# A change to a kernel

A Trainium2 kernel in raw Bass. Each change is traced through the code before it is run; then its result is given, and at the end why.

## The inputs

The reference program's inputs, by name, type and shape:

~~~text
x: float32 [64, 128, 512]
ctx_2048: float32 [64, 128, 512]
mask_BxS2_bk0: bool [64, 128]
L0_ffn_G: float32 [512, 8]
L0_ffn_gate_w: float32 [8, 64, 512]
L0_ffn_up_w: float32 [8, 64, 512]
L0_ffn_down_w: float32 [8, 512, 64]
L0_ffn_lora_A: float32 [8, 16, 512]
L0_ffn_lora_B: float32 [8, 512, 16]
~~~

## The kernel

This version passes the check below. Parts that the changes do not touch are left out, as marked.

~~~python
from contextlib import ExitStack
import numpy as np
import concourse.bass as bass
from concourse import mybir
F32 = mybir.dt.float32
F32R = mybir.dt.float32r
BF16 = mybir.dt.bfloat16
I32 = mybir.dt.int32
U32 = mybir.dt.uint32
U8 = mybir.dt.uint8
ALU = mybir.AluOpType
ACT = mybir.ActivationFunctionType
AX = mybir.AxisListType
B, S, D = 64, 128, 512
P = 128
KD = D // P
E, FE, R = 8, 64, 16
TOK = B * S
EPS = 1e-5
BIG = 1e30
SCALE = 1.0 / np.sqrt(float(D))
TB = 4
NB = B // TB
# ... lines 24 to 29 left out
XW, SHIFT, RSTD, W1, ROW1, W2, ROW2, TOKEN = 520, 512, 513, 514, 515, 516, 517, 518
ZW = D + XW
# ... lines 32 to 55 left out
RX, RC, RE = 11, 6, 16
assert RC % 2 == 0
CG, CT = D, D + E
CW = CT + KD * (S + E)
RO, RS = 9, 12
RI = RO + RS
IDENT, BEFORE, BASE, ROW0, LAST0, IOTA, NEXT, PART, SIGN, LOW, IDS, STRIPS, PACK = np.cumsum(
    [0, P, P, 2 * E, 2 * E, 2 * E, E, SEG, 1, 1, 1, TB, 2 * E]).tolist()
NCONST = PACK + len(GROUPS)
def xattn_moe(nc, x, cc, mask, wg, dn, g, consts, out):
    with ExitStack() as stack:
        def sb_of(held, name, shape, dt=F32):
            return held.enter_context(nc.sbuf_tensor(name, [P] + shape, dt))
        def sb(name, shape, dt=F32):
# ... lines 70 to 74 left out
        bank0, bank1, bank2, bank3 = (bank(f"bank{i}") for i in range(4))
        rd_ps = [stack.enter_context(nc.psum_tensor(f"rd{i}", [P, 1024], F32)) for i in range(2)]
        RD, RG = 256, 768
        xT_ps, sc_ps, pT_ps, rt_ps = bank0, bank1, bank2, bank3
# ... lines 79 to 85 left out
        g_strip, g_parts = sb("g_strip", [KD, GP]), sb("g_parts", [S])
        const_sb = sb("const_sb", [NCONST])
        ident = const_sb[:, IDENT:IDENT + P]
        before, after, ones, tile_of = sb("before", [P], BF16), sb("after", [P], BF16), sb("ones", [P], BF16), sb("tile_of", [B], BF16)
        base = sb("base", [2 * E], BF16)
        nhalf = sb("nhalf", [2, TB])
        pad, zeros = sb("pad", [ZW]), sb("zeros", [S])
# ... lines 93 to 99 left out
        counts, filled, n_blocks = sb("counts", [2, E], I32), sb("filled", [2, E], I32), sb("n_blocks", [2, E], I32)
        left_i, total127, filled128 = sb("left_i", [2, E], I32), sb("total127", [2, E]), sb("filled128", [2, E])
# ... lines 102 to 105 left out
        lanes, skip = sb("lanes", [2, COVER - KA], BF16), sb("skip", [2, COVER - KA], I32)
        expert, table, first_row = sb("expert", [2]), sb("table", [4]), sb("first_row", [2, NQ], I32)
        packed = sb("packed", [2, len(GROUPS)], I32)
        with ExitStack() as sweep:
            dn_hi = sb_of(sweep, "dn_hi", [2, D])
            x_sb = sb_of(sweep, "x_sb", [RX, D + E])
            cc_sb = sb_of(sweep, "cc_sb", [RC, CW])
            mask_sb, any_sb = sb_of(sweep, "mask_sb", [S], U8), sb_of(sweep, "any_sb", [1])
            bias, valid = sb_of(sweep, "bias", [S + E], BF16), sb_of(sweep, "valid", [B])
# ... lines 115 to 118 left out
            std1 = sb_of(sweep, "std1", [2, TB])
            xn, xnT = sb_of(sweep, "xn", [2, D]), sb_of(sweep, "xnT", [2, KD, P])
            masked, rowmin = sb_of(sweep, "masked", [2, S]), sb_of(sweep, "rowmin", [2, 1])
            prob, rowsum, rinv = sb_of(sweep, "prob", [2, S]), sb_of(sweep, "rowsum", [2, 1]), sb_of(sweep, "rinv", [2, 1])
            pT = sb_of(sweep, "pT", [2, S])
            xe = sb_of(sweep, "xe", [RE, XW])
# ... lines 125 to 135 left out
        x_loaded = [sem(f"x_loaded{i}") for i in range(RX)]
# ... lines 137 to 143 left out
        xT_done, xnT_ready, scores_done = map(sem, ("xT_done", "xnT_ready", "scores_done"))
# ... lines 145 to 148 left out
        strips_done, strips_ready, prod_done, prod_ready, part_ready = map(
            sem, ("strips_done", "strips_ready", "prod_done", "prod_ready", "part_ready"))
# ... lines 151 to 153 left out
        lsum_ready, linv_ready, count_done, place_ready, row_ready, token_ready, weight_ready = map(
            sem, ("lsum_ready", "linv_ready", "count_done", "place_ready", "row_ready", "token_ready", "weight_ready"))
        x1_scattered = [sem(f"x1_scattered{i}") for i in range(RE // TB)]
# ... lines 157 to 166 left out
        def dn_part(i):
            return (dn_a, dn_b)[i % 2][:, i // 2, 0:D]
# ... lines 169 to 177 left out
        def in_sweep(t, stage):
            return 0 <= t - stage < B
# ... lines 180 to 187 left out
        def _(sp):
            def load_x(n):
                if n >= RX:
                    sp.wait_ge(x1_ready, n - RX + 1)
                sp.dma_start(x_sb[:, n % RX, 0:D], x[n]).then_inc(x_loaded[n % RX], 16)
# ... lines 193 to 213 left out
            for n in range(5, B):
# ... lines 215 to 221 left out
                if n % 6 == 4 and (n - 10) // 6 in range(E):
# ... lines 223 to 225 left out
                    sp.dma_start(x1_rows[at:at + P, :], pad[:, D:ZW]).then_inc(padded[0], 16)
# ... lines 227 to 229 left out
            def load_block(q):
                k, at = divmod(q, NQ)
# ... lines 232 to 234 left out
                if k == 0:
                    sp.dma_start(rows_of(q)[:, D:ZW], x1_rows[bass.ds(first, P), :]).then_inc(row_loaded[q % RI], 16)
                else:
                    sp.dma_start(rows_of(q), z_rows[bass.ds(first, P), :]).then_inc(row_loaded[q % RI], 16)
            def scattered(batches):
                for i in range(RE // TB):
                    sp.wait_ge(x1_scattered[i], all_left(batches, i, RE // TB) * TB)
# ... lines 242 to 247 left out
            for q in range(2 * NQ):
# ... lines 249 to 253 left out
                if q == KA:
                    sp.wait_ge(tabT_ready, 2)
                    scattered(NB)
# ... lines 257 to 264 left out
        def _(pe):
# ... lines 266 to 272 left out
            def by_feature(n, k, width):
                at = CT + k * (S + E)
                return cc_sb[:, n % RC, at:at + width]
            def scores(n):
                pe.wait_ge(xnT_ready, n + 1)
                pe.wait_ge(cc_loaded[n % RC], 16 * (n // RC + 1))
                if n >= 1:
                    pe.wait_ge(masked_ready, n)
                    pe.wait_ge(part_ready, n)
# ... lines 282 to 284 left out
                pe.matmul(sc_ps[:, 0:S + E], tile_of[:, n:n + 1].broadcast_to([P, S]), bias[:], start=True, stop=False)
                for k in range(KD):
                    if k == KD // 2 and n >= 1:
                        turn_prob(n - 1)
                    mm = pe.matmul(sc_ps[:, 0:S + E], xnT[:, n % 2, k, :], by_feature(n, k, S + E), start=False, stop=(k == KD - 1))
                mm.then_inc(scores_done, 1)
            def strips_by_g(i):
# ... lines 292 to 297 left out
                for k in range(0, KD, 2):
                    for j in range(4):
                        mm = pe.matmul(rd_ps[0][j * GP:(j + 1) * GP, STRIP:STRIP + S], g_strip[:, k + j % 2, :], by_feature(2 * i + j // 2, k + j % 2, S),
                                       start=(k == 0), stop=(k == KD - 2))
                mm.then_inc(strips_done, 1)
            def context_by_g(i):
                pe.wait_ge(strips_ready, i + 1)
                pe.matmul(rd_ps[0][:, PROD:PROD + 2 * E], g_parts[:], const_sb[:, STRIPS:STRIPS + 2 * E], start=True, stop=True).then_inc(prod_done, 1)
# ... lines 306 to 311 left out
            def turn_prob(n):
# ... lines 313 to 315 left out
                pe.transpose(pT_ps[:, 0:S], prob[:, n % 2, :], ident).then_inc(pT_done, 1)
# ... lines 317 to 350 left out
            def turn_table(i):
                (lo, hi), (first, last) = blocks_of(i), groups_of(i)
                pe.wait_ge(table_ready, 2 * i + 2)
                for k in range(4):
                    what = const_sb[:, PACK + first:PACK + last] if k < 2 else ident[:, lo:hi]
# ... lines 356 to 367 left out
            for t in range(SWEEP):
                if in_sweep(t, 1):
# ... lines 370 to 374 left out
                if in_sweep(t, 2) and t % 2 == 0:
                    context_by_g((t - 2) // 2)
                if in_sweep(t, 0):
                    turn_x(t)
                if in_sweep(t, 2):
                    readout(t - 2)
                if in_sweep(t, 1) and t % 2 == 1:
                    strips_by_g((t - 1) // 2)
                if in_sweep(t, 7) and (t - 7) % TB == 0:
# ... lines 384 to 400 left out
            def expert_at(q):
                k, at = divmod(q, NQ)
# ... lines 403 to 422 left out
            def down(q, at):
# ... lines 424 to 428 left out
                pe.matmul(y_ps[j][:], ggT_a[:, j, :], a_flat[:, bass.ds(at, D)], start=True, stop=False)
                pe.matmul(y_ps[j][:], ggT_b[:, j, :], b_flat[:, bass.ds(at, D)], start=False, stop=True).then_inc(y_done, 1)
# ... lines 431 to 433 left out
            for t in range(TICKS):
                turn, into, gated, back = (in_tick(t, i) for i in range(4))
                if t == 1:
                    pe.wait_ge(part_ready, B)
# ... lines 438 to 451 left out
                if t == RANKED:
                    rank(NB - 1)
                if t == SHARED:
                    total(NB)
# ... lines 456 to 462 left out
        def _(act):
            def keep_xT(n):
                act.wait_ge(xT_done, n + 1)
                if n >= 2:
                    act.wait_ge(scores_done, n - 1)
                act.copy(xnT[:, n % 2, :, :], xT_ps[:].rearrange("p (k s) -> p k s", k=KD)).then_inc(xnT_ready, 1)
            def keep_pT(n):
# ... lines 470 to 472 left out
                act.activation(pT[:, n % 2, :], pT_ps[:, 0:S], ACT.Copy, scale=valid[:, n:n + 1]).then_inc(pT_ready, 1)
            def keep_strips(i):
# ... lines 475 to 477 left out
                act.copy(g_parts[:], rd_ps[0][:, STRIP:STRIP + S]).then_inc(strips_ready, 1)
            def keep_prod(i):
                slot = 2 * i % RC
                act.wait_ge(prod_done, i + 1)
                act.copy(cc_sb[:, slot:slot + 2, CG:CT], rd_ps[0][:, PROD:PROD + 2 * E].rearrange("p (n e) -> p n e", n=2)).then_inc(prod_ready, 1)
            def normalise_x(n):
                m, b = divmod(n, TB)
                if m < 2:
                    act.wait_ge(early_step, 5 * early_group(n) + 5)
                else:
                    act.wait_ge(x_norm_ready, 2 * (m - 1))
                if n >= 2:
                    act.wait_ge(xT_done, n - 1)
                act.activation(xn[:, n % 2, :], x_sb[:, n % RX, 0:D], ACT.Identity, scale=norm[:, m % 2, 0, b, 1:2],
                               bias=norm[:, m % 2, 0, b, 0:1]).then_inc(xn_ready, 1)
            def down_hi(i):
                act.wait_ge(dn_loaded, 16 * (i + 1))
                if i >= 2:
                    act.wait_ge(dn_ready, i - 1)
                act.activation(dn_hi[:, i % 2, :].bitcast(F32R), dn_part(i).bitcast(F32), ACT.Copy, scale=const_sb[:, SIGN:SIGN + 1]).then_inc(dn_hi_ready, 1)
            def down_left(i):
                act.wait_ge(dn_hi_ready, i + 1)
                act.activation(dn_part(i).bitcast(F32), dn_part(i).bitcast(F32), ACT.Copy, scale=const_sb[:, LOW:LOW + 1]).then_inc(dn_low_left, 1)
            def softmax_exp(n):
                act.wait_ge(masked_ready, n + 1)
                if n >= 2:
                    act.wait_ge(pT_done, n - 1)
# ... lines 505 to 510 stand in the diff
                act.activation(lexp[:], lexp[:], ACT.Exp).then_inc(lexp_ready, 1)
            act.dma_start(mask_sb[0:B, :], mask).then_inc(mask_loaded, 16)
            act.dma_start(const_sb[:], consts).then_inc(const_loaded, 16)
            act.dma_start(g_sb[:], g).then_inc(g_loaded, 16)
            act.wait_ge(const_loaded, 16)
            act.copy(tile_of[:], ident[:, 0:B]).then_inc(before_ready, 1)
            act.copy(before[:], const_sb[:, BEFORE:BEFORE + P]).then_inc(before_ready, 1)
            act.copy(base[:], const_sb[:, BASE:BASE + 2 * E]).then_inc(before_ready, 1)
            normalise_x(0)
            act.wait_ge(valid_done, 1)
            act.copy(valid[:], rt_ps[:, 0:B]).then_inc(valid_ready, 1)
            act.wait_ge(valid_ready, 1)
            for t in range(SWEEP):
                if in_sweep(t, 2) and t % 2 == 0:
                    keep_strips((t - 2) // 2)
                if in_sweep(t, 2):
                    keep_pT(t - 2)
                if in_sweep(t, 2) and t % 2 == 0:
                    keep_prod((t - 2) // 2)
                if t + 2 in SUMS_AT:
# ... lines 531 to 536 stand in the diff
                    softmax_exp(t - 1)
                if in_sweep(t, -1):
                    normalise_x(t + 1)
                if in_sweep(t, 8) and (t - 8) % TB == 0:
                    router_exp((t - 8) // TB)
            def normalise(q):
                row = rows_of(q)
                act.wait_ge(row_loaded[q % RI], 16 * (q // RI + 1))
                act.activation(row[:, 0:D], row[:, D:2 * D], ACT.Identity, scale=row[:, D + RSTD:D + RSTD + 1],
                               bias=row[:, D + SHIFT:D + SHIFT + 1]).then_inc(h_ready, 1)
            def keep_hT(q):
                act.wait_ge(hT_done, q + 1)
                if q >= 2:
                    act.wait_ge(gu_done, q - 1)
                act.copy(hT[:, q % 2, :, :], hT_ps[q % 2][:].rearrange("p (k s) -> p k s", k=KD)).then_inc(hT_ready, 1)
            def half_tanh(q):
                act.wait_ge(gu_done, q + 1)
                if q >= 2:
                    act.wait_ge(t1_ready, q - 1)
                act.activation(th[:, q % 2, :], gu_ps[q % 2][:, 0:FE], ACT.Tanh, scale=0.5).then_inc(th_ready, 1)
            def gated_hi(q):
                act.wait_ge(ggT_done, q + 1)
                if q >= 2:
                    act.wait_ge(y_done, q - 1)
                act.copy(ggT_a[0:KG, q % 2, :], gT_ps[0:KG, 0:P]).then_inc(hi_ready, 1)
            normalise(0)
            normalise(1)
            for t in range(TICKS):
# ... lines 565 to 573 left out
                if t == SHARED - 1:
                    router_exp(NB - 1)
        @block.vector
        def _(dve):
            def early_stats(n):
                dve.wait_ge(x_loaded[n % RX], 16 * (n // RX + 1))
                if n >= 2:
                    dve.wait_ge(mv1_ready, n - 1)
                dve.bn_stats(st1[:, n % 2, :], x_sb[:, n % RX, 0:D]).then_inc(st1_done, 1)
# ... lines 583 to 585 left out
            def stats_x(n):
                m, b = divmod(n, TB)
                dve.wait_ge(x_loaded[n % RX], 16 * (n // RX + 1))
                if m >= 4 and b == 0:
                    dve.wait_ge(moment, MOMENTS * (m - 3))
                dve.bn_stats(stats[:, (m - 1) % 2, 0, b, :], x_sb[:, n % RX, 0:D]).then_inc(x_stats, 1)
            def kinds(j):
                return slice(0 if j + 1 < NB else 1, 2)
            def moment_sums(j):
                of = stats[:, j % 2, kinds(j), :, :]
                if j + 1 < NB:
# ... lines 597 to 600 left out
                else:
                    dve.wait_ge(norm_step, 3 * (j - 1))
                    dve.wait_ge(x_norm_ready, 2 * min(j - 1, NB - 2))
                dve.tensor_tensor(apart[:, kinds(j), :], of[:, :, :, 1], of[:, :, :, 4], ALU.subtract).then_inc(moment, 1)
                dve.tensor_tensor(means[:, kinds(j), :], of[:, :, :, 1], of[:, :, :, 4], ALU.add).then_inc(moment, 1)
                dve.tensor_tensor(sums[:, kinds(j), :], of[:, :, :, 2], of[:, :, :, 5], ALU.add).then_inc(moment, 1)
            def moment_square(j):
                dve.wait_ge(moment, MOMENTS * (j - 1) + 1)
                dve.scalar_tensor_tensor(out=apart[:, kinds(j), :], in0=apart[:, kinds(j), :], scalar=D / 4.0, in1=apart[:, kinds(j), :],
                                         op0=ALU.mult, op1=ALU.mult).then_inc(moment, 1)
            def moment_add(j):
                dve.wait_ge(moment, MOMENTS * (j - 1) + 4)
                dve.tensor_tensor(sums[:, kinds(j), :], sums[:, kinds(j), :], apart[:, kinds(j), :], ALU.add).then_inc(moment, 1)
            def moment_var(j):
                dve.wait_ge(moment, MOMENTS * (j - 1) + 5)
                dve.tensor_scalar(var[:, kinds(j), :], sums[:, kinds(j), :], 1.0 / D, EPS, ALU.mult, ALU.add).then_inc(moment, 1)
            def x_norm(m):
                dve.wait_ge(x_scale_ready, m - 1)
                dve.wait_ge(moment, MOMENTS * (m - 1))
                dve.wait_ge(part_ready, TB * (m - 1))
                dve.scalar_tensor_tensor(out=norm[:, m % 2, 0, :, 0], in0=means[:, 0, :], scalar=-0.5, in1=norm[:, m % 2, 0, :, 1],
                                         op0=ALU.mult, op1=ALU.mult).then_inc(x_norm_ready, 1)
                dve.tensor_tensor(std1[:, m % 2, :], var[:, 0, :], norm[:, m % 2, 0, :, 1], ALU.mult).then_inc(x_norm_ready, 1)
            def mask_rows():
                dve.wait_ge(mask_loaded, 16)
                dve.tensor_reduce(any_sb[0:B, :], mask_sb[0:B, :], AX.X, ALU.max).then_inc(any_ready, 1)
                dve.memset(bias[:], 0.0).then_inc(bias_ready, 1)
                dve.wait_ge(any_ready, 1)
                dve.wait_ge(bias_ready, 1)
                dve.tensor_scalar(bias[0:B, 0:S], mask_sb[0:B, :], any_sb[0:B, :], BIG, ALU.subtract, ALU.mult).then_inc(bias_ready, 1)
            def mask_scores(n):
                dve.wait_ge(scores_done, n + 1)
                if n >= 2:
# ... lines 634 to 642 stand in the diff
                    dve.wait_ge(x1_ready, n - 1)
                dve.reciprocal(rinv[:, n % 2, :], rowsum[:, n % 2, :]).then_inc(rinv_ready, 1)
            def add_readout(n):
                m, b = divmod(n, TB)
                dve.wait_ge(rinv_ready, n + 1)
                dve.wait_ge(readout_done, n + 1)
                if n >= RE and b == 0:
                    slots = RE // TB
                    dve.wait_ge(x1_scattered[m % slots], 16 * TB * (m // slots))
                dve.wait_ge(part_ready, n + 1)
                dve.scalar_tensor_tensor(out=xe[:, n % RE, 0:D + E], in0=rd_ps[n % 2][:, RD:RG + E], scalar=rinv[:, n % 2, :], in1=x_sb[:, n % RX, :],
                                         op0=ALU.mult, op1=ALU.add).then_inc(x1_ready, 1)
            def stats_x1(n):
                m, b = divmod(n, TB)
                dve.wait_ge(x1_ready, n + 1)
                if m >= 2 and b == 0:
                    dve.wait_ge(moment, MOMENTS * (m - 1))
                dve.bn_stats(stats[:, (m + 1) % 2, 1, b, :], xe[:, n % RE, 0:D]).then_inc(x1_stats, 1)
            def slots_of(m):
                at = TB * m % RE
                return slice(at, at + TB)
            def best(n):
                m, b = divmod(n, TB)
                dve.wait_ge(x1_ready, n + 1)
                if m >= 2 and b == 0:
                    dve.wait_ge(gap_step, 2 * (m - 1))
                dve.max(top[:, m % 2, b, :], xe[:, n % RE, D:D + E]).then_inc(top_ready, 1)
            def which_best(n):
                m, b = divmod(n, TB)
# ... lines 672 to 674 left out
                dve.max_index(which[:, m % 2, b, :], top[:, m % 2, b, :], xe[:, n % RE, D:D + E]).then_inc(which_ready, 1)
# ... lines 676 to 684 left out
            def choose_hot(m):
# ... lines 686 to 688 left out
                dve.tensor_tensor(hot[:, m % 2, :, :].rearrange("p b (k e) -> p b k e", k=2),
                                  pair[:].rearrange("p b (k o) -> p b k o", o=1).broadcast_to([P, TB, 2, E]),
                                  const_sb[:, IOTA:IOTA + E].rearrange("p (b k e) -> p b k e", b=1, k=1).broadcast_to([P, TB, 2, E]),
                                  ALU.is_equal).then_inc(hot_ready, 1)
            def locate_place(m):
                counted = rt_ps[:, 0:TB * 2 * E]
                dve.wait_ge(count_done, m + 1)
                dve.wait_ge(hot_ready, m + 1)
                if m >= 1:
                    dve.wait_ge(row_ready, m)
                dve.tensor_tensor(place[:].rearrange("p b k e -> p (b k e)"), counted, hot[:, m % 2, :, :].rearrange("p b f -> p (b f)"),
                                  ALU.mult).then_inc(place_ready, 1)
            def locate_row(m):
                dve.wait_ge(place_ready, m + 1)
                with nc.allow_low_precision(reason="one row number and zeros, exact in float32"):
                    dve.tensor_reduce(xe[:, slots_of(m), ROW1:ROW2 + 1:2].bitcast(I32), place[:], AX.X, ALU.add).then_inc(row_ready, 1)
            def weigh_sum(m):
                dve.wait_ge(lexp_ready, m + 1)
                dve.tensor_reduce(lsum[:], lexp[:, :, 0:E], AX.X, ALU.add).then_inc(lsum_ready, 1)
            def weigh_inverse(m):
                dve.wait_ge(lsum_ready, m + 1)
                dve.reciprocal(linv[:], lsum[:]).then_inc(linv_ready, 1)
            def weigh_row(m):
                own = slots_of(m)
                dve.wait_ge(linv_ready, m + 1)
# ... lines 714 to 721 stand in the diff
                dve.wait_ge(mean_ready, 1)
                dve.tensor_tensor(g_strip[:, :, 0:E], g_sb[:], g_mean[:].rearrange("p (k e) -> p k e", k=1).broadcast_to([P, KD, E]), ALU.subtract).then_inc(g_centred, 1)
            EARLY = 4
            q_here = const_sb[:, PART:PART + 1]
            def per_pass(at, n):
                return const_sb[:, at:at + 2 * n].rearrange("p (k e) -> p k e", k=2)
            def tally():
                return rt_ps[:, 0:2 * E].rearrange("p (k e) -> p k e", k=2)
            def early_counts():
                dve.wait_ge(tab_set, 5)
                dve.wait_ge(total_done, 1)
                dve.tensor_tensor(counts[:], tally(), per_pass(ROW0, E), ALU.subtract).then_inc(tab_step, 1)
            def early_filled():
                dve.wait_ge(tab_step, 1)
                dve.tensor_scalar(filled[:], counts[:], 7, None, ALU.logical_shift_right).then_inc(tab_step, 1)
            def early_scan():
                dve.wait_ge(tab_step, 2)
                dve.tensor_scalar(scan[0][:, :, Z:Z + E], filled[:], 1.0, None, ALU.mult).then_inc(tab_step, 1)
                dve.tensor_scalar(filled128[:], filled[:], -float(P), None, ALU.mult).then_inc(tab_step, 1)
            def late_counts():
                dve.wait_ge(total_done, 2)
                dve.tensor_tensor(total127[:], tally(), per_pass(LAST0, E), ALU.subtract).then_inc(tab_step, 1)
            def late_left():
                dve.wait_ge(tab_step, 17)
                dve.tensor_tensor(left_i[:], total127[:], filled128[:], ALU.add).then_inc(tab_step, 1)
# ... lines 747 to 749 left out
            def late_count():
                dve.wait_ge(tab_step, 19)
                dve.tensor_scalar(n_left[:], n_blocks[:], 1.0, None, ALU.mult).then_inc(tab_step, 1)
            def late_sums():
                dve.wait_ge(tab_step, 39)
                dve.tensor_reduce(expert[:], picked[:], AX.X, ALU.add).then_inc(tab_step, 1)
                dve.tensor_reduce(jumps[:], jump[:], AX.X, ALU.add).then_inc(tab_step, 1)
            def overlap_sums():
                dve.wait_ge(over_step, 4)
                dve.tensor_reduce(over[:], jump[:], AX.X, ALU.add).then_inc(over_step, 1)
            def sum_step(done, i, n):
                have, to, step = scan[i % 2], scan[1 - i % 2], 1 << i
                dve.wait_ge(tab_step, done + i)
                dve.tensor_tensor(to[:, :, Z:Z + n], have[:, :, Z:Z + n], have[:, :, Z - step:Z - step + n], ALU.add).then_inc(tab_step, 1)
            def place_blocks(done, n):
                dve.wait_ge(tab_step, done)
                dve.tensor_scalar(past[:, :, 0:n], scan[1][:, :, Z:Z + n], q_here, None, ALU.is_le).then_inc(tab_step, 1)
                dve.tensor_scalar(row_at[:, :, 0:n + 1], scan[1][:, :, Z - 1:Z + n], q_here, -float(P), ALU.subtract, ALU.mult).then_inc(tab_step, 1)
            def place_starts(done, n):
                dve.wait_ge(tab_step, done + 2)
                dve.tensor_tensor(row_at[:, :, 0:n + 1], row_at[:, :, 0:n + 1], starts[:, :, 0:n + 1], ALU.add).then_inc(tab_step, 1)
            def jump_blocks(done, n):
                dve.wait_ge(tab_step, done)
                dve.tensor_tensor(jump[:, :, 0:n], row_at[:, :, 1:n + 1], row_at[:, :, 0:n], ALU.subtract).then_inc(tab_step, 1)
                dve.tensor_tensor(picked[:, :, 0:n], past[:, :, 0:n],
                                  const_sb[:, NEXT:NEXT + n].rearrange("p (k e) -> p k e", k=1).broadcast_to([P, 2, n]), ALU.mult).then_inc(tab_step, 1)
            def jump_past(done, n):
                dve.wait_ge(tab_step, done + 2)
                dve.tensor_tensor(jump[:, :, 0:n], jump[:, :, 0:n], past[:, :, 0:n], ALU.mult).then_inc(tab_step, 1)
                dve.tensor_reduce(expert[:], picked[:, :, 0:n], AX.X, ALU.add).then_inc(tab_step, 1)
            def jump_sums(done, n):
                dve.wait_ge(tab_step, done + 4)
                dve.tensor_reduce(jumps[:], jump[:, :, 0:n], AX.X, ALU.add).then_inc(tab_step, 1)
            def set_table(done):
                dve.wait_ge(tab_step, done)
                dve.tensor_tensor(jumps[:], jumps[:], row_at[:, :, 0], ALU.add).then_inc(tab_step, 1)
                dve.tensor_scalar(table[:, 0:2], expert[:], 1.0, None, ALU.mult).then_inc(table_ready, 1)
            def set_rows(done):
                dve.wait_ge(tab_step, done + 1)
                dve.tensor_scalar(table[:, 2:4], jumps[:], float(NOWHERE), None, ALU.min).then_inc(table_ready, 1)
            def keep_skip():
                dve.wait_ge(lanes_done, 1)
                dve.tensor_scalar(skip[:].rearrange("p k q -> p (k q)"), rt_ps[:, OVER:OVER + 2 * (COVER - KA)], q_here, float(ROWS),
                                  ALU.is_gt, ALU.mult).then_inc(skip_ready, 1)
            def keep_table(i):
                (lo, hi), (first, last) = blocks_of(i), groups_of(i)
                at = TABLES[i] + 2 * (last - first)
                dve.wait_ge(tabT_done, i + 1)
                dve.tensor_copy(packed[KEPT:KEPT + 1, :, first:last], rt_ps[KEPT:KEPT + 1, TABLES[i]:at].rearrange("p (k g) -> p k g", k=2))
                dve.tensor_copy(first_row[KEPT:KEPT + 1, :, lo:hi],
                                rt_ps[KEPT:KEPT + 1, at:at + 2 * (hi - lo)].rearrange("p (k q) -> p k q", k=2)).then_inc(tabT_ready, 1)
            dve.memset(zeros[:], 0.0)
            dve.memset(g_strip[:, :, E:GP], 0.0).then_inc(g_centred, 1)
            dve.memset(scan[0][:], 0.0).then_inc(tab_set, 1)
            dve.memset(scan[1][:], 0.0).then_inc(tab_set, 1)
            dve.memset(starts[:], float(NOWHERE)).then_inc(tab_set, 1)
            dve.memset(bounds[:], 0.0).then_inc(tab_set, 1)
            early_stats(0)
            early_mean(0)
            early_stats(1)
            early_mean(1)
            mask_rows()
            for n in (2, 3):
                early_stats(n)
                early_mean(n)
# ... lines 815 to 821 stand in the diff
                if in_sweep(t, 3):
                    which_best(t - 3)
                if j is not None:
                    moment_sums(j)
                if in_sweep(t, 2):
                    row_weights(t - 2)
                if j is not None:
                    moment_square(j)
                if in_sweep(t, 6) and (t - 6) % TB == 0:
                    choose_pair((t - 6) // TB)
                if j is not None:
                    moment_add(j)
                if in_sweep(t, 8) and (t - 8) % TB == 0:
# ... lines 835 to 841 stand in the diff
                    early_counts()
                if t == TALLY + 2:
                    sum_step(EARLY, 0, E)
                if t == TALLY + 3:
                    place_blocks(EARLY + 3, E)
                if t == TALLY + 4:
                    jump_past(EARLY + 6, E)
                if t == TALLY + 5:
                    set_rows(EARLY + 11)
                if in_sweep(t, 6) and (t - 6) % TB == 0:
                    choose_hot((t - 6) // TB)
                if j is not None:
                    moment_var(j)
                if in_sweep(t, 8) and (t - 8) % TB == 0:
                    locate_row((t - 8) // TB)
                if in_sweep(t, 9) and (t - 9) % TB == 0:
                    weigh_row((t - 9) // TB)
                if t == 1:
                    centre_g()
                if t >= 3:
                    for n in read_ahead(t):
                        stats_x(n)
                else:
                    for n in read_ahead(t)[0:1]:
                        early_stats(n)
# ... lines 867 to 874 left out
                if in_sweep(t, 2):
# ... lines 876 to 894 left out
                if in_sweep(t, 2):
                    best(t - 2)
                if t % TB == 2 and t // TB + 1 in range(2, NB):
                    x_norm(t // TB + 1)
                if in_sweep(t, 8) and (t - 8) % TB == 0:
# ... lines 900 to 904 left out
            choose_pair(NB - 1)
            moment_sums(NB)
            choose_hot(NB - 1)
            moment_square(NB)
            moment_add(NB)
            moment_var(NB)
# ... lines 911 to 914 left out
            def gated(q):
# ... lines 916 to 919 left out
                dve.scalar_tensor_tensor(out=halves(t1[:, j, :])[:, 0:3:2, :], in0=halves(th[:, j, :]), scalar=1.0, in1=halves(gu_ps[j][:, 0:FE]),
                                         op0=ALU.add, op1=ALU.mult).then_inc(t1_ready, 1)
# ... lines 922 to 924 left out
                dve.tensor_tensor(gg[:, j, :].rearrange("p (i c) -> p i c", i=2), t1[:, j, :].rearrange("p (i c) -> p i c", i=2),
                                  twice(gu_ps[j][:, FE:GU]), ALU.mult).then_inc(gg_ready, 1)
# ... lines 927 to 932 left out
                dve.tensor_copy(ggT_a[KG:P, q % 2, :], ggT_a[0:Q, q % 2, :].bitcast(F32))
                dve.tensor_copy(ggT_b[KG:P, q % 2, :], ggT_a[2 * Q:KG, q % 2, :].bitcast(F32)).then_inc(again, 1)
            def add_expert(q):
                (k, at), row = divmod(q, NQ), rows_of(q)
                weight, to = D + (W1, W2)[k], D + (ROW2, TOKEN)[k]
                dve.wait_ge(y_done, q + 1)
                if KA <= at < COVER:
                    dve.wait_ge(skip_ready, 1)
                    place_at = row[:, to:to + 1].bitcast(I32)
                    dve.tensor_tensor(place_at, place_at, skip[:, k, at - KA:at - KA + 1], ALU.add)
                dve.scalar_tensor_tensor(out=row[:, D:2 * D], in0=y_ps[q % 2][:], scalar=row[:, weight:weight + 1], in1=row[:, D:2 * D],
                                         op0=ALU.mult, op1=ALU.add).then_inc(z_ready, 1)
            dve.memset(t1[:, :, Q:2 * Q], 2.0)
            for t in range(TICKS):
                into, part, back = (in_tick(t, i) for i in (1, 2, 3))
                if into is not None:
                    gated(into)
                if part is not None:
                    gated_lo(part)
                    gated_again(part)
                if back is not None:
                    add_expert(back)
                if t == RANKED + 1:
                    locate_place(NB - 1)
# ... lines 957 to 963 stand in the diff
                    late_counts()
                if t == COUNTED + 1:
                    late_left()
                if t == COUNTED + 2:
                    late_blocks()
                if t == COUNTED + 3:
                    late_count()
                if t == SUMMED:
                    late_sums()
                if t == TABLE:
                    keep_table(1)
                if t == OVERLAP:
                    overlap_sums()
                if t == SKIP:
                    keep_skip()
        @block.gpsimd
        def _(pool):
            def early_norms(i):
                lo, hi = early[i]
                m, b, done = lo // TB, slice(lo % TB, lo % TB + hi - lo), 5 * i
                pool.wait_ge(mv1_ready, hi)
                if i >= 1:
                    pool.wait_ge(early_step, done)
                pool.tensor_scalar(var[:, 0, b], mv[:, m, b, 1], EPS, None, ALU.add).then_inc(early_step, 1)
                pool.tensor_scalar(neg[:, 0, b], mv[:, m, b, 0], -1.0, None, ALU.mult).then_inc(early_step, 1)
                pool.wait_ge(early_step, done + 2)
                pool.tensor_tensor(norm[:, m, 0, b, 1], var[:, 0, b], nhalf[:, 0, b], ALU.pow).then_inc(early_step, 1)
                pool.wait_ge(early_step, done + 3)
                pool.tensor_tensor(norm[:, m, 0, b, 0], neg[:, 0, b], norm[:, m, 0, b, 1], ALU.mult).then_inc(early_step, 1)
                pool.tensor_tensor(std1[:, m, b], var[:, 0, b], norm[:, m, 0, b, 1], ALU.mult).then_inc(early_step, 1)
            def x_scale(m):
                pool.wait_ge(moment, MOMENTS * (m - 1))
                pool.wait_ge(xn_ready, TB * (m - 1))
                pool.tensor_tensor(norm[:, m % 2, 0, :, 1], var[:, 0, :], nhalf[:, 0, :], ALU.pow).then_inc(x_scale_ready, 1)
            def norms(m):
                own = slice(TB * m % RE, TB * m % RE + TB)
                pool.wait_ge(moment, MOMENTS * (m + 1))
                pool.wait_ge(which_ready, TB * m + TB)
                if m >= 1:
                    pool.wait_ge(norm_step, 3 * m)
                pool.tensor_scalar(neg[:, 1, :], means[:, 1, :], -0.5, None, ALU.mult).then_inc(norm_step, 1)
# ... lines 1005 to 1010 stand in the diff
                pool.wait_ge(norm_step, 3 * m + 3)
                if m >= 1:
                    pool.wait_ge(weight_ready, m)
                pool.tensor_tensor(lexp[:, :, 0:E], mine, mine[:, :, 0:1].broadcast_to([P, TB, E]), ALU.subtract).then_inc(gap_step, 1)
                pool.wait_ge(gap_step, 2 * m + 1)
                pool.tensor_tensor(lexp[:, :, 0:E], lexp[:, :, 0:E], xe[:, own, RSTD:RSTD + 1].broadcast_to([P, TB, E]), ALU.mult).then_inc(gap_step, 1)
            def rows_at(row, at):
                return bass.IndirectOffsetOnAxis(ap=row[:, at:at + 1].bitcast(I32), axis=0)
            def turn_gaps(m):
                pool.wait_ge(gap_step, 2 * m + 2)
                pool.wait_ge(pair_ready, m + 1)
                pool.tensor_tensor(lexp[:, :, E], lexp[:, :, 1], turned[:], ALU.mult).then_inc(turn_step, 1)
                pool.wait_ge(turn_step, 2 * m + 1)
                pool.tensor_tensor(lexp[:, :, E + 1], lexp[:, :, 1], lexp[:, :, E], ALU.subtract).then_inc(turn_step, 1)
            def scatter_x1(n):
                m, row = n // TB, xe[:, n % RE, :]
                pool.wait_ge(row_ready, m + 1)
                pool.wait_ge(norm_step, 3 * m + 3)
                pool.wait_ge(token_ready, m + 1)
                pool.wait_ge(weight_ready, m + 1)
                pool.indirect_dma_start(out=x1_rows[:, :], out_offset=rows_at(row, ROW1), in_=row, in_offset=None,
                                        bounds_check=ROWS - 1, oob_is_err=False).then_inc(x1_scattered[m % (RE // TB)], 16)
            def down_parts(i):
                pool.wait_ge(dn_low_left, i + 1)
                pool.tensor_tensor(dn_part(i), dn_part(i).bitcast(F32), dn_hi[:, i % 2, :], ALU.add).then_inc(dn_ready, 1)
            def scatter_block(q):
                row = rows_of(q)
                pool.wait_ge(z_ready, q + 1)
                if q < NQ:
                    pool.indirect_dma_start(out=z_rows[:, :], out_offset=rows_at(row, D + ROW2), in_=row, in_offset=None,
                                            bounds_check=ROWS - 1, oob_is_err=False).then_inc(row_left[q % RI], 16)
                else:
                    pool.indirect_dma_start(out=out[:, :], out_offset=rows_at(row, D + TOKEN), in_=row[:, D:2 * D], in_offset=None,
                                            bounds_check=TOK - 1, oob_is_err=False).then_inc(row_left[q % RI], 16)
            one, two, others = (slice(Z + i * E, Z + (i + 1) * E) for i in range(3))
            q_here, last_rows, first_rows = const_sb[:, PART:PART + 1], *(
                const_sb[:, at:at + 2 * E].rearrange("p (k e) -> p k e", k=2) for at in (LAST0, ROW0))
            def late_one():
                pool.wait_ge(tab_step, 20)
                pool.tensor_scalar(scan[0][:, :, one], filled128[:], -1.0 / P, None, ALU.mult).then_inc(tab_step, 1)
            def late_two():
                pool.wait_ge(tab_step, 21)
                pool.tensor_scalar(scan[0][:, :, two], n_left[:], 2.0, None, ALU.min).then_inc(tab_step, 1)
                pool.tensor_scalar(starts[:, :, 2 * E:SEG], n_left[:], -float(P), None, ALU.mult).then_inc(tab_step, 1)
            def late_others():
                pool.wait_ge(tab_step, 23)
                pool.tensor_tensor(scan[0][:, :, others], n_left[:], scan[0][:, :, two], ALU.subtract).then_inc(tab_step, 1)
                pool.tensor_tensor(starts[:, :, E:2 * E], starts[:, :, 2 * E:SEG], total127[:], ALU.add).then_inc(tab_step, 1)
            def late_starts():
                pool.wait_ge(tab_step, 25)
                pool.tensor_tensor(starts[:, :, E:2 * E], starts[:, :, E:2 * E], last_rows, ALU.add).then_inc(tab_step, 1)
                pool.tensor_scalar(starts[:, :, 2 * E:SEG], scan[0][:, :, two], float(P), None, ALU.mult).then_inc(tab_step, 1)
            def late_thirds():
                pool.wait_ge(tab_step, 27)
                pool.tensor_tensor(starts[:, :, 2 * E:SEG], starts[:, :, 2 * E:SEG], starts[:, :, E:2 * E], ALU.add).then_inc(tab_step, 1)
            def late_scan(i):
                have, to, step = scan[i % 2], scan[1 - i % 2], 1 << i
                pool.wait_ge(tab_step, 28 + i)
                pool.tensor_tensor(to[:, :, Z:Z + SEG], have[:, :, Z:Z + SEG], have[:, :, Z - step:Z - step + SEG], ALU.add).then_inc(tab_step, 1)
            def late_past():
                pool.wait_ge(tab_step, 33)
                pool.tensor_scalar(past[:], scan[1][:, :, Z:Z + SEG], q_here, None, ALU.is_le).then_inc(tab_step, 1)
                pool.tensor_scalar(row_at[:], scan[1][:, :, Z - 1:Z + SEG], q_here, -float(P), ALU.subtract, ALU.mult).then_inc(tab_step, 1)
            def late_rows():
                pool.wait_ge(tab_step, 35)
                pool.tensor_tensor(row_at[:], row_at[:], starts[:], ALU.add).then_inc(tab_step, 1)
                pool.tensor_tensor(picked[:], past[:], const_sb[:, NEXT:NEXT + SEG].rearrange("p (k e) -> p k e", k=1).broadcast_to([P, 2, SEG]),
                                   ALU.mult).then_inc(tab_step, 1)
            def late_jump():
# ... lines 1080 to 1082 left out
                pool.tensor_tensor(jump[:], jump[:], past[:], ALU.mult).then_inc(tab_step, 1)
            def late_table():
                pool.wait_ge(tab_step, 41)
                pool.tensor_tensor(jumps[:], jumps[:], row_at[:, :, 0], ALU.add).then_inc(tab_step, 1)
                pool.tensor_scalar(table[:, 0:2], expert[:], 1.0, None, ALU.mult).then_inc(table_ready, 1)
                pool.wait_ge(tab_step, 42)
                pool.tensor_scalar(table[:, 2:4], jumps[:], float(NOWHERE), None, ALU.min).then_inc(table_ready, 1)
# ... lines 1090 to 1092 left out
            def overlap_jump():
                pool.wait_ge(over_step, 2)
                pool.tensor_tensor(jump[:], bounds[:, :, 1:], bounds[:, :, 0:SEG], ALU.subtract).then_inc(over_step, 1)
                pool.wait_ge(over_step, 3)
                pool.tensor_tensor(jump[:], jump[:], past[:], ALU.mult).then_inc(over_step, 1)
            def overlap_rows():
                pool.wait_ge(over_step, 5)
                pool.wait_ge(table_ready, 4)
                pool.tensor_tensor(over[:], over[:], table[:, 2:4], ALU.subtract).then_inc(over_step, 1)
                pool.wait_ge(over_step, 6)
                pool.tensor_scalar(over[:], over[:], 0.0, float(P), ALU.max, ALU.min).then_inc(over_step, 1)
            def overlap_lanes():
                pool.wait_ge(over_step, 7)
                for k in range(2):
                    pool.tensor_scalar(lanes[:, k, :], ident[:, KA:COVER], over[:, k:k + 1], None, ALU.mult).then_inc(over_step, 1)
            pool.memset(ones[:], 1.0).then_inc(ones_set, 1)
            pool.memset(nhalf[:], -0.5).then_inc(set_up, 1)
            pool.memset(avg, 1.0 / D).then_inc(avg_set, 1)
            pool.memset(pad[:], 0.0).then_inc(pad_set, 1)
            pool.wait_ge(set_up, 1)
            for i in range(len(early)):
                early_norms(i)
            pool.wait_ge(pad_set, 1)
            pool.wait_ge(const_loaded, 16)
            pool.tensor_scalar(after[:], const_sb[:, BEFORE:BEFORE + P], -1.0, 1.0, ALU.mult, ALU.add).then_inc(after_set, 1)
            pool.tensor_scalar(pad[:, D + ROW2:D + TOKEN + 1].bitcast(I32), const_sb[:, PART:PART + 1].broadcast_to([P, 2]), float(ROWS), None, ALU.add).then_inc(pad_set, 1)
            for t in range(SWEEP):
# ... lines 1120 to 1125 stand in the diff
                    norms((t - 6) // TB)
                if in_sweep(t, 7) and (t - 7) % TB == 0:
                    gaps((t - 7) // TB)
                    turn_gaps((t - 7) // TB)
                if t in SUMS_AT:
                    down_parts(SUMS_AT.index(t))
# ... lines 1132 to 1137 stand in the diff
                scatter_block(q)
                if q % 3 == 2 and q // 3 in range(TB):
                    scatter_x1(B - TB + q // 3)
                if q == COUNTED + 1:
                    late_one()
                    late_two()
                if q == COUNTED + 2:
                    late_others()
                if q == COUNTED + 3:
                    late_starts()
                if q == COUNTED + 4:
                    late_thirds()
                    late_scan(0)
                if q == COUNTED + 5:
                    late_scan(1)
                    late_scan(2)
                if q == COUNTED + 6:
                    late_scan(3)
                    late_scan(4)
                if q == COUNTED + 7:
                    late_past()
                if q == COUNTED + 8:
                    late_rows()
                if q == COUNTED + 9:
# ... lines 1162 to 1172 left out
def kernel(x, ctx_2048, mask_BxS2_bk0, L0_ffn_G, L0_ffn_gate_w, L0_ffn_up_w, L0_ffn_down_w, L0_ffn_lora_A, L0_ffn_lora_B):
# ... lines 1174 to 1178 left out
    by_feature = ctx.transpose(0, 2, 1).reshape(B, KD, P, S).transpose(0, 2, 1, 3)
    by_feature = np.concatenate([by_feature, np.broadcast_to(g, (B, P, KD, E))], 3).reshape(B, P, KD * (S + E))
# ... lines 1181 to 1201 left out
    consts[:, IDS:IDS + TB] = np.arange(P)[:, None] + P * np.arange(TB)
# ... lines 1203 to 1209 left out
    args.append(nc.dram_tensor("out_x", (TOK, D), F32, kind="ExternalOutput").ap())
    xattn_moe(nc, *args)
    return run_bass_kernel_spmd(nc, [arrays], core_ids=[0]).results[0]["out_x"].reshape(B, S, D)
~~~

## The check

Each version is built for the chip and then run in the instruction-level simulator with its race detector on. The run must end, and the outputs must be finite and agree with the reference within bounds. A version can fail by a data race, a semaphore race, a deadlock, NaN or inf, wrong values, a read of memory that it has not written, or a refusal by the build. The simulator fills memory that was never written with NaN and refuses most reads of bytes that still belong to an earlier tile.

## Change 1, to the kernel above

~~~diff
--- before.py
+++ after.py
@@ -505,6 +505,10 @@
                     act.wait_ge(rinv_ready, n - 1)
                 act.activation(prob[:, n % 2, :], masked[:, n % 2, :], ACT.Exp, scale=-1.0, bias=rowmin[:, n % 2, :],
                                accum_out=rowsum[:, n % 2, :]).then_inc(prob_ready, 1)
+            def keep_part(n):
+                m, b = divmod(n, TB)
+                act.wait_ge(scores_done, n + 1)
+                act.activation(x_sb[:, n % RX, D:D + E], sc_ps[:, S:S + E], ACT.Copy, scale=std1[:, m % 2, b:b + 1]).then_inc(part_ready, 1)
             def router_exp(m):
                 act.wait_ge(gap_step, 2 * m + 2)
                 act.wait_ge(turn_step, 2 * m + 2)
@@ -531,6 +535,8 @@
                     down_hi(SUMS_AT.index(t + 2))
                 if t in SUMS_AT:
                     down_left(SUMS_AT.index(t))
+                if in_sweep(t, 1):
+                    keep_part(t - 1)
                 if in_sweep(t, 0):
                     keep_xT(t)
                 if in_sweep(t, 1):
@@ -634,9 +640,6 @@
                     dve.wait_ge(prob_ready, n - 1)
                 dve.tensor_tensor_reduce(masked[:, n % 2, :], sc_ps[:, 0:S], zeros[:], -SCALE, 3e38, ALU.add, ALU.min,
                                          rowmin[:, n % 2, :]).then_inc(masked_ready, 1)
-            def keep_part(n):
-                m, b = divmod(n, TB)
-                dve.tensor_scalar(x_sb[:, n % RX, D:D + E], sc_ps[:, S:S + E], std1[:, m % 2, b:b + 1], None, ALU.mult).then_inc(part_ready, 1)
             def row_weights(n):
                 dve.wait_ge(prob_ready, n + 1)
                 if n >= 2:
@@ -714,8 +717,6 @@
                 dve.scalar_tensor_tensor(out=xe[:, own, W1:W2 + 1:2], in0=lexp[:, :, E:E + 2], scalar=0.5,
                                          in1=linv[:].rearrange("p (b o) -> p b o", o=1).broadcast_to([P, TB, 2]),
                                          op0=ALU.mult, op1=ALU.mult).then_inc(weight_ready, 1)
-            def number(m):
-                dve.tensor_scalar(xe[:, slots_of(m), TOKEN].bitcast(I32), const_sb[:, IDS:IDS + TB], float(TB * P * m), None, ALU.add).then_inc(token_ready, 1)
             def centre_g():
                 dve.wait_ge(mean_done, 1)
                 dve.tensor_copy(g_mean[:], pT_ps[:, GMEAN:GMEAN + E]).then_inc(mean_ready, 1)
@@ -815,7 +816,6 @@
             for t in range(SWEEP):
                 if in_sweep(t, 1):
                     mask_scores(t - 1)
-                    keep_part(t - 1)
                 j = t // TB if t % TB == 2 and t // TB in range(1, NB) else None
                 if j is not None:
                     stats_x1(t - 3)
@@ -835,7 +835,6 @@
                     locate_place((t - 8) // TB)
                 if in_sweep(t, 9) and (t - 9) % TB == 0:
                     weigh_inverse((t - 9) // TB)
-                    number((t - 9) // TB)
                 if in_sweep(t, 3) and j is None:
                     stats_x1(t - 3)
                 if t == TALLY + 1:
@@ -957,7 +956,6 @@
                     locate_row(NB - 1)
                 if t == SHARED:
                     weigh_sum(NB - 1)
-                    number(NB - 1)
                     weigh_inverse(NB - 1)
                     weigh_row(NB - 1)
                 if t == COUNTED:
@@ -1005,6 +1003,9 @@
                 pool.tensor_tensor(xe[:, own, RSTD], var[:, 1, :], nhalf[:, 1, :], ALU.pow).then_inc(norm_step, 1)
                 pool.wait_ge(norm_step, 3 * m + 2)
                 pool.tensor_tensor(xe[:, own, SHIFT], neg[:, 1, :], xe[:, own, RSTD], ALU.mult).then_inc(norm_step, 1)
+            def number(m):
+                own = slice(TB * m % RE, TB * m % RE + TB)
+                pool.tensor_scalar(xe[:, own, TOKEN].bitcast(I32), const_sb[:, IDS:IDS + TB], float(TB * P * m), None, ALU.add).then_inc(token_ready, 1)
             def gaps(m):
                 mine = top[:, m % 2, :, :]
                 own = slice(TB * m % RE, TB * m % RE + TB)
@@ -1120,6 +1121,8 @@
                 if in_sweep(t, 10):
                     pool.wait_ge(x1_ready, min(t - 2, B))
                     scatter_x1(t - 10)
+                if in_sweep(t, 9) and (t - 9) % TB == 0:
+                    number((t - 9) // TB)
                 if t % TB == 2 and t // TB + 1 in range(2, NB):
                     x_scale(t // TB + 1)
                 if in_sweep(t, 6) and (t - 6) % TB == 0:
@@ -1132,6 +1135,7 @@
             for n in range(SWEEP - 10, B - TB):
                 scatter_x1(n)
             norms(NB - 1)
+            number(NB - 1)
             gaps(NB - 1)
             turn_gaps(NB - 1)
             for q in range(2 * NQ):
~~~

### Trace

1. The diff, in order.
   - ACT gains `keep_part(n)`: it waits on `scores_done`, reads `sc_ps[:, S:S + E]` (bank1) and `std1`, writes `x_sb[:, n % RX, D:D + E]` and increments `part_ready`.
   - The ACT sweep calls it as `keep_part(t - 1)` before `keep_xT(t)`.
   - DVE loses `keep_part`, `number` and their calls.
   - Pool gains `number(m)`, which writes `xe[:, own, TOKEN]` and increments `token_ready`. It is called at t = 4m + 9, and after `norms(NB - 1)`.

2. Are the new operands legal? ACT reads fp32 PSUM and writes SBUF with a `[P, 1]` scale, as the ACT entry allows. `S + E` is 136 fp32, which fits in one bank. Pool's `number` touches only SBUF (`const_sb`, `xe`), each a `[128, 4]` view. `pool.wait_ge(const_loaded, 16)` comes before the sweep, so `IDS` is present. Token numbers stay below 8192, exact in fp32.

3. Is `std1` written before ACT reads it? For n = 0, `normalise_x(0)` waited for `early_step` of its group plus 5, which includes the group's `std1` write. For n = 8 (m = 2), `normalise_x(8)` waits `x_norm_ready` >= 2, both increments of `x_norm(2)`, the second being `std1`. For n = 63 the value is 28, the last of `x_norm(15)`. ACT runs `normalise_x(n)` ticks before `keep_part(n)`. For overwriting, `x_norm(m)` waits `part_ready` at `TB * (m - 1)`: at m = 2 it is 4, batches 0 to 3. That closes both directions.

4. Can `keep_part(n)` overwrite `x_sb` columns that `add_readout(n - 11)` still reads? At n = 11, `load_x(11)` waits `x1_ready` >= 1. Its load precedes `stats_x(11)`, then `moment`, then `x_norm(2)`, which ACT awaited. The chain holds for later groups. The reader `add_readout(n)` has `dve.wait_ge(part_ready, n + 1)`, now a cross-engine wait.

5. Does ACT stall for ever? At tick 1 `keep_part(0)` needs `scores_done` 1; `scores(0)` needs `xnT_ready` 1 from tick 0. At tick 20, `scores(19)` needs `part_ready` 19, from `keep_part(18)` on ACT in tick 19, and `xnT_ready` 20, from `keep_xT(19)` there. Its inner `turn_prob(18)` uses `prob`, made by `softmax_exp(18)`, also tick 19. At tick 64 the same holds for n = 63. The call of `scores` lies in left-out PE lines; nothing printed makes a cycle.

6. Does `number` hit live logits? `D + E` is 520, so `TOKEN` 518 is a logit column. `best` and `which_best` read it. `norms(m)` runs earlier on Pool and has `pool.wait_ge(which_ready, TB * m + TB)`. For m = 0, norms is at t = 6 and number at t = 9; the last `number` also follows `norms(NB - 1)`. Slot reuse at m = 4, t = 25: `x1_ready` >= 23 was awaited, beyond `add_readout(16)`, which waited for the old scatters. The last number follows `x1_ready` waits past `add_readout(60)`. `scatter_x1` keeps its `token_ready` wait: batch m starts at t = 4m + 10, after the number at 4m + 9. Closed.

7. What about removed DVE order? `part_ready` no longer implies that `mask_scores` finished. `scores(n)` still also waits `masked_ready` n. In the later phase `pe.wait_ge(part_ready, B)` is alone in print, but PE's transpose of the last `prob` depends on `softmax_exp(63)`, which waited `masked_ready` 64. No overwrite of bank1 is exposed by that.

8. Do the two readers of bank1 stay apart? `mask_scores(n)` on DVE waits `scores_done` n + 1 and reads `sc_ps[:, 0:S]`. `keep_part(n)` on ACT has only `act.wait_ge(scores_done, n + 1)` and reads `sc_ps[:, S:S + E]`. At n = 0, value 1 releases both; at n = 30, value 31; at n = 63, value 64. ACT does not wait `masked_ready` until `softmax_exp(n)`, after `keep_part`, and DVE awaits `part_ready` n + 1 no earlier than in `add_readout`. Both cover 128 partitions of the same 2 KiB bank, in different columns. The Trainium skill's PSUM page says ScalarE-read with VectorE-read on one bank and quadrant collides, disjoint columns included, without arbitration. Formerly DVE issued both. No printed line closes this.

9. Weighing: operands, `std1`, `x_sb`, `xe` and progress close. What remains is the unordered ACT and DVE pair on bank1, released together by every `scores_done`. Since both are reads, the bytes cannot be corrupted by overwriting, and the doubt is whether the detector counts read against read. The forecast is a PSUM bank conflict at the first batch, with a pass as the serious alternative.

Verdict before the run: it fails with a data race (chance of passing: 42 in 100).

### Result

The version failed with a data race.

~~~text
PsumBankConflict: PSUM bank conflict (core 0): Activation READ(bank1) and the earlier DVE READ(bank1) both use PSUM bank 1, partitions 0-31, and nothing orders them: the earlier instruction is DVE instruction #18 and engine Activation is only synchronized with DVE instructions through #13.
Prior Instruction I-14760 : DVE TENSOR_TENSOR_REDUCE_ADD_MIN wait:S[scores_done]>=1 out=[dt.float32@masked_set:[[256, 128], [1, 128]], dt.float32@rowmin_set:[[2, 128], [1, 1]]] in=[dt.float32@bank1_set:[[512, 128], [1, 128]], dt.float32@zeros_set:[[128, 128], [1, 128]], 300000000000000000000000000000000000000, -0.044194173824159216] isa_opcode=174 verify=True op_name=TENSOR_TENSOR_REDUCE_ADD_MIN rd1_en=True subdim=0 shape=CustomDveShape.TTSS imm2=0.0 row=1 perf_max=0 stateful=False 
Current Instruction I-12105 : ACT Activation wait:S[scores_done]>=1 out=[dt.float32@x_sb_set+512:[[5720, 128], [1, 8]]] in=[dt.float32@bank1_set+128:[[512, 128], [1, 8]], 0, dt.float32@std1_set:[[8, 128], [1, 1]], 0] func=ActivationFunctionType.Copy  update:S[part_ready]++1
~~~

## Trying a fix

Step 8 found it: DVE instruction #18, `mask_scores(0)`, and ACT `keep_part(0)` both wait only for `scores_done` >= 1 and read bank1; ACT's synchronization reaches only DVE #13. `keep_part` must wait for `masked_ready` at n + 1, which `softmax_exp(n)` already awaits, only later.

~~~diff
--- before.py
+++ after.py
@@ -509,4 +509,5 @@
                 m, b = divmod(n, TB)
                 act.wait_ge(scores_done, n + 1)
+                act.wait_ge(masked_ready, n + 1)
                 act.activation(x_sb[:, n % RX, D:D + E], sc_ps[:, S:S + E], ACT.Copy, scale=std1[:, m % 2, b:b + 1]).then_inc(part_ready, 1)
             def router_exp(m):
~~~

Each ACT read of bank1 now follows the DVE read of the same batch, and `scores(n + 1)` still awaits both. `part_ready` again implies `masked_ready`. The new risk is a cycle, since the wait stands before `keep_xT(n + 1)`; but `mask_scores(n)` needs `scores(n)` and `softmax_exp(n - 2)`, both earlier. Left-out lines and a fault hidden in the moved `number` remain possible, yet a pass is likely. Chance of passing: 85 in 100.

The patched version passed the check.

The pass confirms that ordering each ACT read of bank1 after DVE's read removes the conflict without a deadlock; the patched version was not run on a chip. The patch cures the fault and keeps both moves. It gives up some freedom: `keep_xT(n + 1)` now queues behind `mask_scores(n)`. Calling `keep_part(t - 1)` after `softmax_exp(t - 1)` would also order the two reads; that was not tried.

## Why change 1 failed

The deciding rule is on the Trainium skill's PSUM page: two engines in one bank and quadrant conflict, reads against reads and disjoint columns included. Before the change both reads were DVE instructions, so this rule between two engines did not apply to them.

A run on a chip would go wrong whenever the reads overlap in time: that page measured `PSUM_COLLISION` on 20/20 executes for this pairing, and mostly wrong data for colliding readers.

The trace in hindsight. Step 8 decided it, and the run bore it out. The result settles the doubt left in step 9, "whether the detector counts read against read": it does. Step 9's comfort that "the bytes cannot be corrupted by overwriting" does not protect the readers, which can receive wrong values from an intact bank. Step 5 rested on left-out PE lines and says so. Step 4 leans on the left-out body of `read_ahead`, and step 7 on the left-out waits of `turn_prob`, without saying so. The patched version showed no second fault.

To carry over. When a PSUM access moves from one engine to another, list every read and write of that bank and quadrant by the other engines, at any column, and find a wait or a chain of waits that orders each pair; a shared producer semaphore alone does not order the two accesses that it releases.
